# Splitting each step's side work into a part before and a part after the value products, with new bank, load and down-projection orders

A Trainium2 kernel in raw Bass, reviewed for correctness before it was run.

## The reference

~~~python
import numpy as np
import jax
import jax.numpy as jnp
def _softmax(x, axis=-1):
    return jax.nn.softmax(x, axis=axis)
def _gelu(x):
    return jax.nn.gelu(x, approximate=True)
def _silu(x):
    return jax.nn.silu(x)
def _sigmoid(x):
    return jax.nn.sigmoid(x)
def _layernorm(x, axis=-1, eps=1e-05):
    m = jnp.mean(x, axis=axis, keepdims=True)
    v = jnp.var(x, axis=axis, keepdims=True)
    return (x - m) / jnp.sqrt(v + eps)
def _scatter_add(tgt, idx, src, axis=0):
    return tgt.at[idx].add(src)
def _segment_sum(src, seg, n):
    return jax.ops.segment_sum(src, seg, n)
kernel_name = 'mk_seq_postln_d1_jaxref_r8_890d24'
def setup_inputs(seed: int=0):
    np.random.seed(seed)
    _w = jnp.asarray
    def _L0_attn_setup():
        import jax, jax.numpy as jnp
        import numpy as np
        B, S, HID = (2, 256, 256)
        NH, D_NOPE, D_ROPE, D_Q, D_V, LORA = (16, 128, 64, 192, 128, 64)
        SCALE = D_Q ** (-0.5)
        EPS = 1e-06
        def _rms_norm(x, weight, eps=EPS):
            xf = x.astype(jnp.float32)
            var = jnp.mean(xf * xf, axis=-1, keepdims=True)
            return (weight * (xf * jax.lax.rsqrt(var + eps))).astype(x.dtype)
        def _rotate_half(x):
            half = x.shape[-1] // 2
            return jnp.concatenate([-x[..., half:], x[..., :half]], axis=-1)
        key = jax.random.key(seed)
        ks = jax.random.split(key, 5)
        return {'hidden_states': jax.random.normal(ks[0], (B, S, HID), dtype=jnp.float32), 'Wq': jax.random.normal(ks[1], (NH * D_Q, HID), dtype=jnp.float32) * 0.02, 'Wkva': jax.random.normal(ks[2], (LORA + D_ROPE, HID), dtype=jnp.float32) * 0.02, 'kv_a_norm_weight': jnp.ones((LORA,), dtype=jnp.float32), 'Wkvb': jax.random.normal(ks[3], (NH * (D_NOPE + D_V), LORA), dtype=jnp.float32) * 0.02, 'Wo': jax.random.normal(ks[4], (HID, NH * D_V), dtype=jnp.float32) * 0.02, 'cos': jnp.ones((1, D_ROPE), dtype=jnp.float32), 'sin': jnp.zeros((1, D_ROPE), dtype=jnp.float32)}
    _L0_attn_in = _L0_attn_setup()
    def _L0_ffn_setup():
        import jax, jax.numpy as jnp
        import numpy as np
        DIM_IN = 256
        DIM_HIDDEN = 1024
        key = jax.random.key(seed)
        k_x, k_g, k_u, k_d = jax.random.split(key, 4)
        s_in = 1.0 / np.sqrt(DIM_IN)
        s_hid = 1.0 / np.sqrt(DIM_HIDDEN)
        x = jax.random.normal(k_x, (4, 256, DIM_IN), dtype=jnp.float32)
        w_gate = jax.random.uniform(k_g, (DIM_HIDDEN, DIM_IN), jnp.float32, -s_in, s_in)
        w_up = jax.random.uniform(k_u, (DIM_HIDDEN, DIM_IN), jnp.float32, -s_in, s_in)
        w_down = jax.random.uniform(k_d, (DIM_IN, DIM_HIDDEN), jnp.float32, -s_hid, s_hid)
        return {'x': x, 'w_gate': w_gate, 'w_up': w_up, 'w_down': w_down}
    _L0_ffn_in = _L0_ffn_setup()
    _d = {'L0_attn_hidden_states': _L0_attn_in['hidden_states'], 'L0_attn_Wq': _L0_attn_in['Wq'], 'L0_attn_Wkva': _L0_attn_in['Wkva'], 'L0_attn_kv_a_norm_weight': _L0_attn_in['kv_a_norm_weight'], 'L0_attn_Wkvb': _L0_attn_in['Wkvb'], 'L0_attn_Wo': _L0_attn_in['Wo'], 'L0_attn_cos': _L0_attn_in['cos'], 'L0_attn_sin': _L0_attn_in['sin'], 'L0_ffn_w_gate': _L0_ffn_in['w_gate'], 'L0_ffn_w_up': _L0_ffn_in['w_up'], 'L0_ffn_w_down': _L0_ffn_in['w_down']}
    _x0 = _d['L0_attn_hidden_states']
    _d['L0_attn_hidden_states'] = jax.random.normal(jax.random.fold_in(jax.random.key(seed), 1), (8, 256, 256), dtype=_x0.dtype)
    del _x0
    return _d
def reference(L0_attn_hidden_states, L0_attn_Wq, L0_attn_Wkva, L0_attn_kv_a_norm_weight, L0_attn_Wkvb, L0_attn_Wo, L0_attn_cos, L0_attn_sin, L0_ffn_w_gate, L0_ffn_w_up, L0_ffn_w_down):
    def _L0_attn_ref(hidden_states, Wq, Wkva, kv_a_norm_weight, Wkvb, Wo, cos, sin):
        import jax, jax.numpy as jnp
        import numpy as np
        B, S, HID = (2, 256, 256)
        NH, D_NOPE, D_ROPE, D_Q, D_V, LORA = (16, 128, 64, 192, 128, 64)
        SCALE = D_Q ** (-0.5)
        EPS = 1e-06
        def _rms_norm(x, weight, eps=EPS):
            xf = x.astype(jnp.float32)
            var = jnp.mean(xf * xf, axis=-1, keepdims=True)
            return (weight * (xf * jax.lax.rsqrt(var + eps))).astype(x.dtype)
        def _rotate_half(x):
            half = x.shape[-1] // 2
            return jnp.concatenate([-x[..., half:], x[..., :half]], axis=-1)
        b, s, _ = hidden_states.shape
        q = (hidden_states @ Wq.T).reshape(b, s, NH, D_Q).transpose(0, 2, 1, 3)
        q_nope, q_pe = (q[..., :D_NOPE], q[..., D_NOPE:])
        ckv = hidden_states @ Wkva.T
        compressed_kv, k_pe = (ckv[..., :LORA], ckv[..., LORA:])
        k_pe = k_pe.reshape(b, s, 1, D_ROPE).transpose(0, 2, 1, 3)
        kv = _rms_norm(compressed_kv, kv_a_norm_weight) @ Wkvb.T
        kv = kv.reshape(b, s, NH, D_NOPE + D_V).transpose(0, 2, 1, 3)
        k_nope, v = (kv[..., :D_NOPE], kv[..., D_NOPE:])
        q_pe = q_pe * cos + _rotate_half(q_pe) * sin
        k_pe = k_pe * cos + _rotate_half(k_pe) * sin
        q_full = jnp.concatenate([q_nope, q_pe], axis=-1)
        k_full = jnp.concatenate([k_nope, jnp.broadcast_to(k_pe, (b, NH, s, D_ROPE))], axis=-1)
        scores = jnp.einsum('bhqd,bhkd->bhqk', q_full, k_full) * SCALE
        causal = jnp.tril(jnp.ones((s, s), dtype=bool))
        scores = jnp.where(causal, scores, jnp.finfo(scores.dtype).min)
        attn = jax.nn.softmax(scores.astype(jnp.float32), axis=-1).astype(v.dtype)
        out = jnp.einsum('bhqk,bhkd->bhqd', attn, v)
        out = out.transpose(0, 2, 1, 3).reshape(b, s, NH * D_V)
        return out @ Wo.T
    def _L0_ffn_ref(x, w_gate, w_up, w_down):
        import jax, jax.numpy as jnp
        import numpy as np
        DIM_IN = 256
        DIM_HIDDEN = 1024
        gate = jnp.einsum('bsd,hd->bsh', x, w_gate)
        up = jnp.einsum('bsd,hd->bsh', x, w_up)
        gated = jax.nn.silu(gate) * up
        return jnp.einsum('bsh,dh->bsd', gated, w_down)
    x = L0_attn_hidden_states
    x = _layernorm(x + _L0_attn_ref(x, L0_attn_Wq, L0_attn_Wkva, L0_attn_kv_a_norm_weight, L0_attn_Wkvb, L0_attn_Wo, L0_attn_cos, L0_attn_sin), axis=-1)
    x = _layernorm(x + _L0_ffn_ref(x, L0_ffn_w_gate, L0_ffn_w_up, L0_ffn_w_down), axis=-1)
    return x
_drawn_inputs = setup_inputs
def setup_inputs(seed=0):
    import zlib
    import numpy as np
    out = dict(_drawn_inputs(seed))
    spreads = {'L0_attn_kv_a_norm_weight': (1.0, 0.6),
     'L0_attn_cos': (1.0, 0.6),
     'L0_attn_sin': (0.0, 0.8)}
    factors = {'L0_attn_Wq': 8.0}
    for name, (base, spread) in spreads.items():
        noise = np.random.default_rng([zlib.crc32(name.encode()), seed]).standard_normal(out[name].shape)
        drawn = base * np.exp(spread * noise) if base else spread * noise
        out[name] = jnp.asarray(drawn.astype(out[name].dtype))
    for name, factor in factors.items():
        out[name] = (out[name] * factor).astype(out[name].dtype)
    return out
~~~

## The kernel before

This version passed the check below.

Parts that the change does not touch are left out, as marked.

~~~python
from contextlib import ExitStack
import concourse.bass as bass
from concourse import mybir
from concourse.alu_op_type import AluOpType as ALU
F32 = mybir.dt.float32
F32R = mybir.dt.float32r
ACT = mybir.ActivationFunctionType
P = 128
NB, S, HID = 8, 256, 256
NH, NOPE, ROPE, DV, LORA = 16, 128, 64, 128, 64
DQ = NOPE + ROPE
FF = 1024
NT = S // P
NC = HID // P
NP = NH // 2
NJ = FF // P
SCALE = float(DQ) ** -0.5
RMS_EPS = 1e-6
LN_EPS = 1e-5
MASKED = -3.0e38
TOP = 3.4e38
SLOTS = 6
SLOT = 896
READERS = {"WKVA": ("dve",), "XT": ("act",), "CKV": ("act",), "A": ("act", "dve"), "KT": ("act", "dve"),
           "WOT": ("act",), "B": ("act", "dve"), "F": ("act", "dve"), "OUT": ("dve",), "X1T": ("act", "dve"),
           "GU": ("act", "dve"), "DN": ("dve",)}
PROLOGUE = [("XT", 0, "Y"), ("WKVA", 0, "G"), ("A", 0, "Y"), ("CKV", 0, "G"), ("A", 1, "Y"), ("KT", 0, "G"),
            ("A", 2, "Y")]
FIRST = [
    [("A", 3, "Y"), ("WOT", 0, "G")],
    [("B", 0, "G"), ("A", 4, "Y"), ("WOT", 1, "G")],
    [("B", 1, "G"), ("A", 5, "Y"), ("XT", 1, "G"), ("WOT", 2, "Y")],
    [("B", 2, "G"), ("A", 6, "Y"), ("CKV", 1, "G"), ("F", 0, "Y"), ("WOT", 3, "G")],
    [("CNORM", 1, None), ("B", 3, "Y"), ("A", 7, "G"), ("F", 1, "Y"), ("WOT", 4, "G")],
    [("XSPLIT", 1, None), ("B", 4, "Y"), ("F", 2, "G"), ("F", 3, "Y"), ("F", 4, "G"), ("WOT", 5, "Y")],
    [("KT", 1, "G"), ("B", 5, "Y"), ("F", 5, "G"), ("F", 6, "Y"), ("F", 7, "G"), ("WOT", 6, "Y")],
    [("B", 6, "G"), ("F", 8, "Y"), ("WOT", 7, "G"), ("F", 9, "Y"), ("F", 10, "G"), ("F", 11, "Y"), ("B", 7, "G")],
]
MIDDLE = [
    [("OUTA", 0, None)],
    [("OUTB", 0, None), ("OUT", 0, "G"), ("OUT", 1, "Y"), ("LN1SUM", 0, None)],
    [("XT", 1, "Y"), ("X1T", 0, "G"), ("CKV", 1, "Y"), ("GU", 0, "G")],
    [("CNORM", 1, None), ("GU", 1, "Y"), ("GU", 2, "G")],
    [("GU", 3, "Y"), ("GU", 4, "G")],
    [("XSPLIT", 1, None), ("GU", 5, "Y"), ("GU", 6, "G")],
    [("KT", 1, "Y"), ("GU", 7, "G"), ("DNA", 0, None)],
    [("DN", 0, "Y"), ("DN", 1, "G"), ("LN2SUM", 0, None)],
]
OF_NEXT = ("XT", "CKV", "CNORM", "XSPLIT", "KT")
LAST = [[e for e in step if e[0] not in OF_NEXT] for step in MIDDLE]
EARLY = ("GU", "DN")
EPILOGUE = [("OUTA", 0, None), ("OUTB", 0, None), ("OUT", 0, "S"), ("OUT", 1, "R"), ("LN1SUM", 0, None),
            ("X1T", 0, "G"), ("GU", 0, "Y"), ("GU", 1, "S"), ("GU", 2, "R"), ("GU", 3, "G"), ("GU", 4, "Y"),
            ("GU", 5, "S"), ("GU", 6, "R"), ("GU", 7, "G"), ("DNA", 0, None), ("DNA", 1, None), ("DN", 0, "Y"),
            ("DN", 1, "S"), ("LN2SUM", 0, None)]
AHEAD = {"middle": (4, 0), "last": (4, 0), "epilogue": (NJ - 1, NJ - 1)}
DEFERRED = ("A", "WOT", "B", "F", "GU", "LN2SUM")
LOADS = [e[:2] for e in PROLOGUE + [e for step in FIRST for e in step] if e[0] in "ABF"]
def layer(nc, x, wq, wkva, norm_w, wkvb, wo, cos, sin, w_gate, w_up, w_down, out):
    with ExitStack() as ctx:
        def sb(name, shape, dt=F32):
            return ctx.enter_context(nc.sbuf_tensor(name, shape, dt))
        def pb(name, shape):
            return ctx.enter_context(nc.psum_tensor(name, shape, F32))
        def sem(name):
            return ctx.enter_context(nc.semaphore(name))
        ident = sb("ident", [P, P])
        mask = sb("mask", [P, 2 * P])
        cosb = sb("cosb", [P, 2, ROPE])
        sinb = sb("sinb", [P, 2, ROPE])
# ... lines 71 to 80 left out
        wot = sb("wot", [P, 2, HID])
        b_hi = sb("b_hi", [P, NP, HID], F32R)
        b_lo = sb("b_lo", [P, NP, HID], F32R)
        ff_hi = [sb(f"{n}_hi", [P, NC, FF], F32R) for n in ("gate", "up")] + [sb("down_hi", [P, NJ, HID], F32R)]
        ff_lo = [sb(f"{n}_lo", [P, NC, FF], F32R) for n in ("gate", "up")] + [sb("down_lo", [P, NJ, HID], F32R)]
        x_in = sb("x_in", [P, NT, HID])
        x_res = sb("x_res", [P, NT, HID])
# ... lines 88 to 151 left out
        dve_passed, pool_passed = sem("dve_passed"), sem("pool_passed")
        gated, h_hi_ready, h_ready = sem("gated"), sem("h_hi_ready"), sem("h_ready")
        def plan():
            now = {("full", k): 0 for k in bank} | {(k, e): 0 for k in bank for e in ("act", "dve")}
            last_use = dict.fromkeys(bank)
            uses = {}
            def add(part, events, slope):
                for kind, arg, k in events:
                    if k is None:
                        continue
                    before = [(e, now[k, e]) for e in ("act", "dve")
                              if last_use[k] and e in READERS[last_use[k]]]
                    now["full", k] += 1
                    for e in READERS[kind]:
                        now[k, e] += 1
                    last_use[k] = kind
                    uses[part, kind, arg] = (k, before, now["full", k], {e: now[k, e] for e in READERS[kind]},
                                             {i: slope(i) for i in now})
            flat = [e for step in MIDDLE for e in step]
            add("prologue", PROLOGUE, lambda i: 0)
            add("first", [e for step in FIRST for e in step], lambda i: 0)
            start = dict(now)
            add("middle", flat, lambda i: 0)
            growth = {i: now[i] - start[i] for i in now}
            for key, use in uses.items():
                if key[0] == "middle":
                    use[4].update(growth)
            for i in now:
                now[i] = start[i] + growth[i] * (NB - 2)
            add("last", [e for step in LAST for e in step], lambda i: 0)
            add("epilogue", EPILOGUE, lambda i: 0)
            return uses
        uses = plan()
        class Use:
            def __init__(self, part, kind, arg, b):
                self.bank, self.before, self.filled, self.after, self.growth = uses[part, kind, arg]
                self.b = b
                self.ps = bank[self.bank]
            def value(self, count, i):
                grow = self.growth[i]
                return self.b * grow + (count - grow) if grow else count
            def wait_free(self, pe):
                for e, count in self.before:
# ... lines 195 to 200 left out
            def is_full(self):
                return full[self.bank]
            def read_by(self, e):
                return read[self.bank, e]
        def done(b, s, more=0):
            return b * NP + (s + 1 + more)
        def hold(eng, semaphore, count, passed):
            eng.wait_ge(semaphore, count)
            eng.sem_inc(passed, 1)
        def after(b, s, n):
            return (b, s + n) if s + n < NP else (b + 1, s + n - NP)
        def run(eng, prologue, step, epilogue):
            def steps(of, left=None):
                for b, s, events, part in of:
                    here = [(kind, arg, part, b) for kind, arg, _ in events]
                    leave = here[-1] if here[-1][0] in DEFERRED and (part, s) != ("last", NP - 1) else None
                    step(b, s, here[:-1] if leave else here, leave, left, part)
                    left = leave
                assert left is None
            prologue()
            steps([(0, s, FIRST[s], "first") for s in range(NP)] + [(1, 0, MIDDLE[0], "middle")])
            with eng.Fori(1, NB - 1) as b:
                steps([(b, s, MIDDLE[s], "middle") for s in range(1, NP)] + [(b + 1, 0, MIDDLE[0], "middle")])
            steps([(NB - 1, s, LAST[s], "last") for s in range(1, NP)])
            epilogue([(kind, arg, "epilogue", NB) for kind, arg, _ in EPILOGUE])
        def everything(events, leave):
            return events + [leave] * bool(leave)
        def follows(b, s, n):
            return not (isinstance(b, int) and b * NP + s + n >= NB * NP)
        a_of = {n: i for i, n in enumerate(LOADS)}
        def slot_of(kind, arg):
            return stage[:, a_of[kind, arg] % SLOTS, :], slot_loaded[a_of[kind, arg] % SLOTS]
        N_DMAS = {"A": 4, "B": 2, "F": 1}
        def slot_count(kind, arg):
            n = a_of[kind, arg]
            return 16 * sum(N_DMAS[k] for k, _ in LOADS[n % SLOTS:n + 1:SLOTS])
        block = ctx.enter_context(nc.Block())
        @block.sync
        def _(sp):
# ... lines 240 to 246 left out
            def load_weights(n):
                kind, i = LOADS[n]
                to, loaded = slot_of(kind, i)
                if n >= SLOTS:
                    k, j = LOADS[n - SLOTS]
                    part = "prologue" if ("prologue", k, j) in uses else "first"
                    Use(part, k, j, 0).wait_full(sp)
                if kind == "A":
# ... lines 255 to 272 left out
            for n in range(len(LOADS)):
                load_weights(n)
                if n == 1:
                    Use("prologue", "XT", 0, 0).wait_full(sp)
                    load_x(1)
                if n == 5:
                    load_res(0)
            Use("first", "XT", 1, 0).wait_full(sp)
            load_x(2)
            with sp.Fori(1, NB - 2) as b:
                Use("middle", "OUT", 1, b).wait_read(sp, "dve")
                load_res(b)
                Use("middle", "XT", 1, b).wait_full(sp)
                load_x(b + 2)
                store_y(b - 1)
            Use("middle", "OUT", 1, NB - 2).wait_read(sp, "dve")
            load_res(NB - 2)
            store_y(NB - 3)
            Use("last", "OUT", 1, NB - 1).wait_read(sp, "dve")
            load_res(NB - 1)
            store_y(NB - 2)
# ... lines 294 to 296 left out
        def _(pe):
# ... lines 298 to 328 left out
            def values(b, s):
                for h in range(2):
                    pe.wait_ge(pt_lo_ready[h], done(b, s))
                if s == 0:
                    pe.wait_ge(c_parts_ready, b + 1)
                if not (isinstance(b, int) and b == 0 and s == 0):
                    pe.wait_ge(o_sum_ready, done(b, s, -1))
                for k in range(NT):
                    cols = slice(0, S) if k == 0 else slice(S, S + P)
                    for pt in (pt_hi, pt_lo):
                        last = nc.tensor.matmul(o_ps[:, :, k * P:S], c_parts[:, k, :, :], pt[:, :, cols],
                                                start=(k == 0 and pt is pt_hi), stop=(k == 1 and pt is pt_lo))
                last.then_inc(o_done, 1)
            def project(b, part, pairs):
                for t in range(NT):
                    use = Use(part, "OUT", t, b)
                    for p in pairs:
                        if t == 0 and p == NP - 1:
                            pe.wait_ge(ot_ready, done(b - 1, NP - 1))
                        cols = slice(t * P, (t + 1) * P)
                        last = three(use.ps[:, 0:HID], ot_hi[:, p, cols], ot_lo[:, p, cols], b_hi[:, p, :],
                                     b_lo[:, p, :], p == 0, p == NP - 1)
                    if pairs[-1] == NP - 1:
                        last.then_inc(use.is_full, 1)
                    elif t == 1:
                        last.then_inc(out_half, 1)
            def down(ps, t, chunks):
                cols = slice(t * P, (t + 1) * P)
                for j in chunks:
                    last = three(ps[:, 0:HID], h_hi[:, j, cols], h_lo[:, j, cols], ff_hi[2][:, j, :],
                                 ff_lo[2][:, j, :], j == 0, j == NJ - 1)
                return last
            def event(kind, arg, part, b):
                if kind in ("CNORM", "XSPLIT", "LN1SUM", "LN2SUM", "OUT"):
                    return
                if kind == "OUTA":
                    for t in range(2):
                        Use(part, "OUT", t, b).wait_free(pe)
                    pe.wait_ge(ot_ready, done(b - 1, NP // 2 - 1))
                    project(b, part, range(0, NP // 2))
                    return
                if kind == "OUTB":
                    project(b, part, range(NP // 2, NP))
                    return
                if kind == "DNA":
                    use = Use(part, "DN", arg, b)
                    use.wait_free(pe)
                    pe.wait_ge(h_ready, (b - 1) * NJ + AHEAD[part][arg])
                    down(use.ps, arg, range(AHEAD[part][arg]))
                    return
                use = Use(part, kind, arg, b)
                ps = use.ps
                if kind != "DN" or AHEAD[part][arg] == 0:
                    use.wait_free(pe)
                if kind == "XT":
                    nb = b + arg
                    pe.wait_ge(x_in_loaded, (nb + 1) * 16)
                    if part == "prologue":
                        pe.wait_ge(ident_ready, 1)
                    for c in range(NC):
                        for t in range(NT):
                            last = nc.tensor.transpose(ps[:, c * S + t * P:c * S + (t + 1) * P],
                                                       x_in[:, t, c * P:(c + 1) * P], ident[:, :])
                elif kind == "WKVA":
                    pe.wait_ge(wkva_loaded, 16)
                    pe.wait_ge(rope_ready, 2)
                    for c in range(NC):
                        last = nc.tensor.matmul(ps[:, c * P:(c + 1) * P], wkva_raw[:, c * P:(c + 1) * P],
                                                kfold[:, :, :], start=True, stop=True)
                elif kind == "CKV":
                    if part == "prologue":
                        Use(part, "WKVA", 0, 0).wait_read(pe, "dve")
                    for t in range(NT):
                        for c in range(NC):
                            last = nc.tensor.matmul(ps[:, t * P:(t + 1) * P], xt[:, c, t * P:(t + 1) * P],
                                                    wkvat[:, c, :], start=(c == 0), stop=(c == NC - 1))
                elif kind == "KT":
                    pe.wait_ge(c_ready, b + arg + 1)
                    for t in range(NT):
# ... lines 408 to 430 left out
                elif kind == "F":
                    w, loaded = slot_of("F", arg)
                    pe.wait_ge(loaded, slot_count("F", arg))
                    for j in range(2):
                        for c in range(2):
                            at = c * 256 + j * P if arg < 8 else j * 256 + c * P
                            src = j * 256 + c * P if arg < 8 else c * 256 + j * P
                            last = nc.tensor.transpose(ps[:, at:at + P], w[:, src:src + P], ident[:, :])
                elif kind == "X1T":
                    pe.wait_ge(x1_ready, b)
                    for c in range(NC):
                        for t in range(NT):
                            last = nc.tensor.transpose(ps[:, c * S + t * P:c * S + (t + 1) * P],
                                                       x1[:, t, c * P:(c + 1) * P], ident[:, :])
                elif kind == "GU":
                    if arg == 0:
                        Use(part, "X1T", 0, b).wait_read(pe, "dve")
                    cols = slice(arg * P, (arg + 1) * P)
                    for g in range(2):
                        for c in range(NC):
                            last = three(ps[:, g * S:(g + 1) * S], ff_hi[g][:, c, cols], ff_lo[g][:, c, cols],
                                         x1t_hi[:, c, :], x1t_lo[:, c, :], c == 0, c == NC - 1)
                elif kind == "DN":
                    pe.wait_ge(h_ready, b * NJ)
                    last = down(ps, arg, range(AHEAD[part][arg], NJ))
                last.then_inc(use.is_full, 1)
            def prologue():
                for kind, arg in (("XT", 0), ("WKVA", 0), ("A", 0), ("CKV", 0), ("A", 1)):
                    event(kind, arg, "prologue", 0)
                queries(0, 0)
                event("KT", 0, "prologue", 0)
                event("A", 2, "prologue", 0)
                Use("prologue", "KT", 0, 0).wait_read(pe, "dve")
                scores(0, 0)
                queries(0, 1)
            def step(b, s, events, leave, left, part):
                transposes(b, s)
                if follows(b, s, 1):
                    if s == NP - 1:
                        Use(part, "KT", 1, b).wait_read(pe, "dve")
                    scores(*after(b, s, 1))
                if follows(b, s, 2):
                    queries(*after(b, s, 2))
                early = [] if follows(b, s, 2) else [e for e in everything(events, leave) if e[0] in EARLY]
                for e in early:
                    event(*e)
                values(b, s)
                for e in everything(events, leave):
                    if e not in early:
                        event(*e)
            def epilogue(events):
                for e in events:
                    event(*e)
            run(pe, prologue, step, epilogue)
        @block.scalar
        def _(act):
            def copy(to, of):
                return nc.scalar.activation(to, of, ACT.Copy)
            def pt_high(b, s, h):
                act.wait_ge(t_done[h], done(b, s))
                copy(pt_hi[:, h, :], t_ps[h][:, 0:3 * P]).then_inc(pt_hi_ready[h], 1)
            def q_parts(b, s):
# ... lines 493 to 502 left out
            def o_low_half(b, s):
                act.wait_ge(o_done, done(b, s))
                copy(o_low[:, :, :], o_ps[LORA:P, :, :]).then_inc(o_low_ready, 1)
            def event(kind, arg, part, b):
                if kind == "XSPLIT":
                    if part != "prologue":
                        act.wait_ge(q_done, done(b, NP - 1))
                    copy(xt_hi[:, :, :], xt[:, :, :]).then_inc(xt_hi_ready, 1)
                    return
                if kind not in READERS or "act" not in READERS[kind]:
                    return
                use = Use(part, kind, arg, b)
                ps = use.ps
                use.wait_full(act)
                if kind == "XT":
                    last = copy(xt[:, :, :], ps[:, :])
                elif kind == "CKV":
                    copy(ckv[:, :, :], ps[:, 0:NT * P]).then_inc(use.read_by("act"), 1)
                    use.wait_read(act, "act")
                    for t in range(NT):
                        last = nc.scalar.activation(squares[:, t, :], ckv[:, t, 0:LORA], ACT.Square,
# ... lines 524 to 539 left out
                elif kind == "F":
                    which, jj = divmod(arg, 4)
                    if which < 2:
                        last = copy(ff_hi[which][:, :, jj * 256:(jj + 1) * 256],
                                    ps[:, :].rearrange("p (c j) -> p c j", c=2))
                    else:
                        last = copy(ff_hi[2][:, 2 * jj:2 * jj + 2, :], ps[:, :])
                elif kind == "X1T":
                    last = copy(x1t_hi[:, :, :], ps[:, :])
                elif kind == "GU":
                    if arg >= 2:
                        Use(part, "GU", arg - 2, b).wait_read(act, "dve")
                    last = nc.scalar.activation(act_g[:, arg % 2, :], ps[:, 0:S], ACT.Tanh, scale=0.5)
                last.then_inc(use.read_by("act"), 1)
            def prologue():
                act.dma_start(x_in[:, :, :], x[0].rearrange("(t p) c -> p t c", p=P)).then_inc(x_in_loaded, 16)
# ... lines 556 to 559 left out
                act.dma_start(normw[:, :], norm_w.rearrange("(a n) -> a n", a=1).partition_broadcast(P))\
                   .then_inc(small_loaded, 16)
                event("XT", 0, "prologue", 0)
                Use("prologue", "XT", 0, 0).wait_read(act, "act")
                event("XSPLIT", 0, "prologue", 0)
                for kind, arg in (("A", 0), ("CKV", 0), ("A", 1)):
                    event(kind, arg, "prologue", 0)
                q_parts(0, 0)
                event("KT", 0, "prologue", 0)
                event("A", 2, "prologue", 0)
                for h in range(2):
                    exps(0, 0, h)
                q_parts(0, 1)
            def step(b, s, events, leave, left, part):
                for h in range(2):
                    pt_high(b, s, h)
                if follows(b, s, 1):
                    for h in range(2):
                        exps(*after(b, s, 1), h)
                if follows(b, s, 2):
                    q_parts(*after(b, s, 2))
                o_low_half(b, s)
                for e in everything(events, leave):
                    event(*e)
            def epilogue(events):
                for e in events:
                    event(*e)
            run(act, prologue, step, epilogue)
        @block.vector
        def _(dve):
            tt, stt = nc.vector.tensor_tensor, nc.vector.scalar_tensor_tensor
            def low(to, of, high):
                return tt(to, of, high.bitcast(F32), ALU.subtract)
            def pt_low(b, s, h):
                dve.wait_ge(pt_hi_ready[h], done(b, s))
                low(pt_lo[:, h, :], t_ps[h][:, 0:3 * P], pt_hi[:, h, :]).then_inc(pt_lo_ready[h], 1)
            def maxima(b, s, h):
                hold(dve, s_done[h], done(b, s), dve_passed)
                for t, cols in ((0, slice(0, P)), (1, slice(P, 3 * P))):
                    last = nc.vector.tensor_tensor_reduce(
                        out=prob[:, h, cols], in0=s_ps[h][:, cols], in1=mask[:, (1 - t) * P:2 * P], scale=-SCALE,
                        scalar=TOP, op0=ALU.add, op1=ALU.min, accum_out=nmax[:, h, t:t + 1])
                last.then_inc(max_ready[h], 1)
            def row_reciprocals(b, s, h):
# ... lines 604 to 608 left out
            def o_add(b, s):
                dve.wait_ge(o_low_ready, done(b, s))
                if not (isinstance(b, int) and b == 0 and s == 0):
                    dve.wait_ge(ot_ready, done(b, s, -1))
                for h in range(2):
                    last = tt(o_sum[h * LORA:(h + 1) * LORA, :], o_ps[0:LORA, h, :], o_low[:, h, :], ALU.add)
                last.then_inc(o_sum_ready, 1)
            def ln_sum(n, residual, banks):
                for t, use in enumerate(banks):
                    use.wait_full(dve)
                    tt(res[:, t, :], use.ps[:, 0:HID], residual[:, t, :], ALU.add).then_inc(use.read_by("dve"), 1)
                    use.wait_read(dve, "dve")
                    last = nc.vector.bn_stats(stats[:, t, :], res[:, t, :])
                last.then_inc(ln_chain, 1)
# ... lines 623 to 626 left out
                dve.wait_ge(ln_chain, n * 2 + 2)
                nc.vector.tensor_scalar(vareps[:, :], moments[:, :, 1], LN_EPS, None, ALU.add).then_inc(vareps_ready, 1)
            def ln_scale(n, to, ready):
                dve.wait_ge(rstd_ready, n + 1)
# ... lines 631 to 633 left out
                last.then_inc(ready, 1)
            def ln2_scale(f):
                dve.wait_ge(y_free, f * 16 + 16)
                ln_scale(f * 2 + 1, y, y_ready)
            def event(kind, arg, part, b):
                if kind == "XSPLIT":
                    dve.wait_ge(xt_hi_ready, b + arg + 1)
# ... lines 641 to 663 left out
                if kind == "WKVA":
                    use.wait_full(dve)
                    last = nc.vector.tensor_copy(wkvat[:, :, :], ps[:, 0:NC * P])
                else:
                    use.wait_read(dve, "act")
                if kind == "KT":
                    last = low(kt_lo[:, :], ps[:, 0:S], kt_hi[:, :])
# ... lines 671 to 679 left out
                elif kind == "F":
# ... lines 681 to 685 left out
                    else:
                        last = low(ff_lo[2][:, 2 * jj:2 * jj + 2, :], ps[:, :].rearrange("p (j c) -> p j c", j=2),
                                   ff_hi[2][:, 2 * jj:2 * jj + 2, :])
                elif kind == "X1T":
                    last = low(x1t_lo[:, :, :], ps[:, :].rearrange("p (c s) -> p c s", c=NC), x1t_hi[:, :, :])
                elif kind == "GU":
                    i = arg % 2
                    stt(act_g[:, i, :], act_g[:, i, :], 1.0, ps[:, 0:S], ALU.add, ALU.mult).then_inc(gated, 1)
                    dve.wait_ge(gated, (b - 1) * NJ + (arg + 1))
                    if arg >= 2:
                        dve.wait_ge(h_ready, (b - 1) * NJ + (arg - 1))
                    last = stt(h_sum[:, i, :], act_g[:, i, :], 0.5, ps[:, S:2 * S], ALU.mult, ALU.mult)
                last.then_inc(use.read_by("dve"), 1)
            def prologue():
                dve.wait_ge(small_loaded, 16 * 5)
# ... lines 701 to 705 left out
                dve.wait_ge(rope_chain, 2)
                tt(ropet[:, :, :], rot[:, :, :], cosb[:, :, :], ALU.add).then_inc(rope_ready, 1)
                nc.vector.tensor_copy(kfold[:, 0, :], ident[:, 0:LORA])
                dve.wait_ge(rope_ready, 1)
                nc.vector.tensor_copy(kfold[:, 1, :], ropet[:, 1, :]).then_inc(rope_ready, 1)
                event("WKVA", 0, "prologue", 0)
                for kind, arg in (("XSPLIT", 0), ("A", 0), ("CKV", 0), ("CNORM", 0), ("A", 1)):
                    event(kind, arg, "prologue", 0)
                q_low(0, 0)
                event("KT", 0, "prologue", 0)
                event("A", 2, "prologue", 0)
                dve.wait_ge(mask_ready, 1)
                for h in range(2):
                    maxima(0, 0, h)
                for h in range(2):
                    row_reciprocals(0, 0, h)
                q_low(0, 1)
            def step(b, s, events, leave, left, part):
                for h in range(2):
                    pt_low(b, s, h)
                if follows(b, s, 1):
                    for h in range(2):
                        maxima(*after(b, s, 1), h)
                if left:
                    event(*left)
                if s == 2 and part != "first":
                    ln_scale((b - 1) * 2, x1, x1_ready)
                if follows(b, s, 1):
                    for h in range(2):
                        row_reciprocals(*after(b, s, 1), h)
                if follows(b, s, 2):
                    q_low(*after(b, s, 2))
                o_add(b, s)
                if left and left[0] == "LN2SUM":
                    ln2_scale(b - 2)
                for e in events:
                    event(*e)
            def epilogue(events):
                ln2_scale(NB - 2)
                for e in events:
                    event(*e)
                    if e[0] == "LN1SUM":
                        ln_scale((NB - 1) * 2, x1, x1_ready)
                ln2_scale(NB - 1)
            run(dve, prologue, step, epilogue)
        @block.gpsimd
        def _(pool):
            def keep(to, of):
                return nc.gpsimd.tensor_scalar(to, of, 1.0, 1.0, ALU.mult, ALU.mult)
            def normalise(b, s, h):
                hold(pool, rrow_ready[h], done(b, s), pool_passed)
# ... lines 757 to 760 left out
            def o_split(b, s):
                pool.wait_ge(o_sum_ready, done(b, s))
                if not (isinstance(b, int) and b == 0):
                    if s == 0:
                        pool.wait_ge(out_half, b)
                    if s == NP // 2:
                        Use("middle", "OUT", 1, b).wait_full(pool)
                pool.sem_inc(pool_passed, 1)
                keep(ot_hi[:, s, :], o_sum[:, :]).then_inc(ot_hi_ready, 1)
# ... lines 770 to 772 left out
            def c_split(nb):
                pool.wait_ge(c_ready, nb + 1)
                if not isinstance(nb, int) or nb > 0:
                    pool.wait_ge(o_done, nb * NP)
                pool.sem_inc(pool_passed, 1)
                keep(c_parts[:, :, 0, :], ckv[:, :, 0:LORA]).then_inc(c_hi_ready, 1)
                pool.wait_ge(c_hi_ready, nb + 1)
                nc.gpsimd.tensor_tensor(c_parts[:, :, 1, :], ckv[:, :, 0:LORA], c_parts[:, :, 0, :].bitcast(F32),
                                        ALU.subtract).then_inc(c_parts_ready, 1)
            def event(kind, arg, part, b):
                if kind == "CKV":
                    pool.wait_ge(msq_ready, b + arg + 1)
                    nc.gpsimd.tensor_tensor(rms[:, :], msq[:, :], mhalf[:, :], ALU.pow).then_inc(rms_ready, 1)
                elif kind in ("LN1SUM", "LN2SUM"):
                    n = (b - 1) * 2 + (kind == "LN2SUM")
                    pool.wait_ge(vareps_ready, n + 1)
                    nc.gpsimd.tensor_tensor(rstd[:, :], vareps[:, :], mhalf[:, :], ALU.pow).then_inc(rstd_ready, 1)
                elif kind == "GU":
                    Use(part, kind, arg, b).wait_read(pool, "dve")
                    pool.sem_inc(pool_passed, 1)
                    keep(h_hi[:, arg, :], h_sum[:, arg % 2, :]).then_inc(h_hi_ready, 1)
                    pool.wait_ge(h_hi_ready, (b - 1) * NJ + (arg + 1))
                    nc.gpsimd.tensor_tensor(h_lo[:, arg, :], h_sum[:, arg % 2, :], h_hi[:, arg, :].bitcast(F32),
                                            ALU.subtract).then_inc(h_ready, 1)
            def prologue():
                nc.gpsimd.memset(ident[:, :], 0.0).then_inc(zeroed, 1)
# ... lines 799 to 805 left out
                half = ROPE // 2
                for k, (sign, base) in enumerate(((-1.0, -half), (1.0, 0))):
                    v = rot[:, :, k * half:(k + 1) * half]
                    nc.gpsimd.affine_select(out=v, in_=v, compare_op=ALU.not_equal, fill=sign, base=base,
                                            pattern=[[-ROPE, 2], [-1, half]], channel_multiplier=1)\
                        .then_inc(rot_ready, 1)
                nc.gpsimd.affine_select(out=mask[:, P:2 * P], in_=mask[:, P:2 * P], compare_op=ALU.is_ge, fill=MASKED,
                                        base=0, pattern=[[-1, P]], channel_multiplier=1).then_inc(mask_ready, 1)
                event("CKV", 0, "prologue", 0)
                c_split(0)
                for h in range(2):
                    normalise(0, 0, h)
            def step(b, s, events, leave, left, part):
                if left and left[0] == "LN2SUM":
                    event(*left)
                if follows(b, s, 1):
                    for h in range(2):
                        normalise(*after(b, s, 1), h)
                if left and left[0] != "LN2SUM":
                    event(*left)
                if s == NP - 1 and follows(b, s, 1):
                    c_split(b + 1)
                o_split(b, s)
                for e in events:
                    event(*e)
            def epilogue(events):
                for e in events:
                    event(*e)
            run(pool, prologue, step, epilogue)
_INS = ["L0_attn_hidden_states", "L0_attn_Wq", "L0_attn_Wkva", "L0_attn_kv_a_norm_weight", "L0_attn_Wkvb",
        "L0_attn_Wo", "L0_attn_cos", "L0_attn_sin", "L0_ffn_w_gate", "L0_ffn_w_up", "L0_ffn_w_down"]
def kernel(**inputs):
    import numpy as _np
    import concourse.bacc as _bacc
    from concourse import mybir as _mybir
    from concourse.bass_utils import run_bass_kernel_spmd as _run
    nc = _bacc.Bacc("TRN2", target_bir_lowering=False, num_devices=1)
    arrays, args = {}, []
    for name in _INS:
        a = _np.ascontiguousarray(inputs[name])
        arrays[f"in_{name}_dram"] = a
        args.append(nc.dram_tensor(f"in_{name}_dram", a.shape, _mybir.dt.from_np(a.dtype), kind="ExternalInput").ap())
    out = nc.dram_tensor("out_dram", (NB, S, HID), _mybir.dt.float32, kind="ExternalOutput").ap()
    layer(nc, *args, out)
    return _run(nc, [arrays], core_ids=[0]).results[0]["out_dram"]
~~~

## The change

Each attention step carries side work for the neighbouring batch: projections, feed-forward chunks and weight preparation. The change splits that work into an `ahead` list, issued before `values(b, s)`, and a `behind` list, issued after it, so TensorE has independent matmuls while it waits for the low halves of the probabilities. The down projection becomes one pass whose first half waits for each hidden chunk separately. LN2SUM is no longer deferred, and the last batch's DN 0 moves in front of `values`.

~~~diff
--- before.py
+++ after.py
@@ -26,37 +26,42 @@
            "GU": ("act", "dve"), "DN": ("dve",)}
 PROLOGUE = [("XT", 0, "Y"), ("WKVA", 0, "G"), ("A", 0, "Y"), ("CKV", 0, "G"), ("A", 1, "Y"), ("KT", 0, "G"),
             ("A", 2, "Y")]
 FIRST = [
-    [("A", 3, "Y"), ("WOT", 0, "G")],
-    [("B", 0, "G"), ("A", 4, "Y"), ("WOT", 1, "G")],
-    [("B", 1, "G"), ("A", 5, "Y"), ("XT", 1, "G"), ("WOT", 2, "Y")],
-    [("B", 2, "G"), ("A", 6, "Y"), ("CKV", 1, "G"), ("F", 0, "Y"), ("WOT", 3, "G")],
-    [("CNORM", 1, None), ("B", 3, "Y"), ("A", 7, "G"), ("F", 1, "Y"), ("WOT", 4, "G")],
-    [("XSPLIT", 1, None), ("B", 4, "Y"), ("F", 2, "G"), ("F", 3, "Y"), ("F", 4, "G"), ("WOT", 5, "Y")],
-    [("KT", 1, "G"), ("B", 5, "Y"), ("F", 5, "G"), ("F", 6, "Y"), ("F", 7, "G"), ("WOT", 6, "Y")],
-    [("B", 6, "G"), ("F", 8, "Y"), ("WOT", 7, "G"), ("F", 9, "Y"), ("F", 10, "G"), ("F", 11, "Y"), ("B", 7, "G")],
+    ([("WOT", 0, "G"), ("A", 3, "Y")], [("F", 0, "G"), ("B", 0, "Y")]),
+    ([("WOT", 1, "G"), ("A", 4, "Y")], [("F", 1, "G"), ("B", 1, "Y")]),
+    ([("WOT", 2, "G"), ("A", 5, "Y")], [("XT", 1, "G"), ("B", 2, "Y"), ("F", 2, "G")]),
+    ([("WOT", 3, "Y"), ("A", 6, "G")], [("CKV", 1, "Y"), ("B", 3, "G"), ("F", 3, "Y")]),
+    ([("WOT", 4, "G"), ("A", 7, "Y")], [("CNORM", 1, None), ("F", 4, "G"), ("B", 4, "Y"), ("F", 5, "G")]),
+    ([("WOT", 5, "Y"), ("F", 6, "G")], [("XSPLIT", 1, None), ("B", 5, "Y"), ("F", 7, "G")]),
+    ([("WOT", 6, "Y"), ("KT", 1, "G")], [("B", 6, "Y"), ("F", 8, "G"), ("F", 9, "Y")]),
+    ([("WOT", 7, "G"), ("F", 10, "Y")], [("B", 7, "G"), ("F", 11, "Y")]),
 ]
 MIDDLE = [
-    [("OUTA", 0, None)],
-    [("OUTB", 0, None), ("OUT", 0, "G"), ("OUT", 1, "Y"), ("LN1SUM", 0, None)],
-    [("XT", 1, "Y"), ("X1T", 0, "G"), ("CKV", 1, "Y"), ("GU", 0, "G")],
-    [("CNORM", 1, None), ("GU", 1, "Y"), ("GU", 2, "G")],
-    [("GU", 3, "Y"), ("GU", 4, "G")],
-    [("XSPLIT", 1, None), ("GU", 5, "Y"), ("GU", 6, "G")],
-    [("KT", 1, "Y"), ("GU", 7, "G"), ("DNA", 0, None)],
-    [("DN", 0, "Y"), ("DN", 1, "G"), ("LN2SUM", 0, None)],
+    ([], [("OUTA", 0, None)]),
+    ([("OUTB", 0, None), ("OUT", 0, "G"), ("OUT", 1, "Y")], [("LN1SUM", 0, None)]),
+    ([("XT", 1, "Y")], [("X1T", 0, "G"), ("CKV", 1, "Y")]),
+    ([("GU", 0, "G")], [("CNORM", 1, None), ("GU", 1, "Y"), ("GU", 2, "G")]),
+    ([("GU", 3, "Y")], [("GU", 4, "G"), ("GU", 5, "Y")]),
+    ([("GU", 6, "G")], [("XSPLIT", 1, None), ("GU", 7, "Y")]),
+    ([("KT", 1, "G")], [("DN", 0, "Y")]),
+    ([("DN", 1, "G")], [("LN2SUM", 0, None)]),
 ]
 OF_NEXT = ("XT", "CKV", "CNORM", "XSPLIT", "KT")
-LAST = [[e for e in step if e[0] not in OF_NEXT] for step in MIDDLE]
-EARLY = ("GU", "DN")
+def in_last(s, ahead, behind):
+    if s == NP - 2:
+        ahead, behind = ahead + behind, []
+    return tuple([e for e in events if e[0] not in OF_NEXT] for events in (ahead, behind))
+LAST = [in_last(s, *events) for s, events in enumerate(MIDDLE)]
 EPILOGUE = [("OUTA", 0, None), ("OUTB", 0, None), ("OUT", 0, "S"), ("OUT", 1, "R"), ("LN1SUM", 0, None),
             ("X1T", 0, "G"), ("GU", 0, "Y"), ("GU", 1, "S"), ("GU", 2, "R"), ("GU", 3, "G"), ("GU", 4, "Y"),
             ("GU", 5, "S"), ("GU", 6, "R"), ("GU", 7, "G"), ("DNA", 0, None), ("DNA", 1, None), ("DN", 0, "Y"),
             ("DN", 1, "S"), ("LN2SUM", 0, None)]
-AHEAD = {"middle": (4, 0), "last": (4, 0), "epilogue": (NJ - 1, NJ - 1)}
-DEFERRED = ("A", "WOT", "B", "F", "GU", "LN2SUM")
-LOADS = [e[:2] for e in PROLOGUE + [e for step in FIRST for e in step] if e[0] in "ABF"]
+AHEAD = {"middle": 0, "last": 0, "epilogue": NJ - 1}
+def in_order(steps):
+    return [e for ahead, behind in steps for e in ahead + behind]
+DEFERRED = ("A", "WOT", "B", "F", "GU")
+LOADS = [e[:2] for e in PROLOGUE + in_order(FIRST) if e[0] in "ABF"]
 def layer(nc, x, wq, wkva, norm_w, wkvb, wo, cos, sin, w_gate, w_up, w_down, out):
     with ExitStack() as ctx:
         def sb(name, shape, dt=F32):
             return ctx.enter_context(nc.sbuf_tensor(name, shape, dt))
@@ -166,20 +171,19 @@
                         now[k, e] += 1
                     last_use[k] = kind
                     uses[part, kind, arg] = (k, before, now["full", k], {e: now[k, e] for e in READERS[kind]},
                                              {i: slope(i) for i in now})
-            flat = [e for step in MIDDLE for e in step]
             add("prologue", PROLOGUE, lambda i: 0)
-            add("first", [e for step in FIRST for e in step], lambda i: 0)
+            add("first", in_order(FIRST), lambda i: 0)
             start = dict(now)
-            add("middle", flat, lambda i: 0)
+            add("middle", in_order(MIDDLE), lambda i: 0)
             growth = {i: now[i] - start[i] for i in now}
             for key, use in uses.items():
                 if key[0] == "middle":
                     use[4].update(growth)
             for i in now:
                 now[i] = start[i] + growth[i] * (NB - 2)
-            add("last", [e for step in LAST for e in step], lambda i: 0)
+            add("last", in_order(LAST), lambda i: 0)
             add("epilogue", EPILOGUE, lambda i: 0)
             return uses
         uses = plan()
         class Use:
@@ -211,21 +215,21 @@
             return (b, s + n) if s + n < NP else (b + 1, s + n - NP)
         def run(eng, prologue, step, epilogue):
             def steps(of, left=None):
                 for b, s, events, part in of:
-                    here = [(kind, arg, part, b) for kind, arg, _ in events]
-                    leave = here[-1] if here[-1][0] in DEFERRED and (part, s) != ("last", NP - 1) else None
-                    step(b, s, here[:-1] if leave else here, leave, left, part)
+                    ahead, behind = ([(kind, arg, part, b) for kind, arg, _ in some] for some in events)
+                    leave = behind.pop() if behind and behind[-1][0] in DEFERRED else None
+                    step(b, s, ahead, behind, leave, left, part)
                     left = leave
                 assert left is None
             prologue()
             steps([(0, s, FIRST[s], "first") for s in range(NP)] + [(1, 0, MIDDLE[0], "middle")])
             with eng.Fori(1, NB - 1) as b:
                 steps([(b, s, MIDDLE[s], "middle") for s in range(1, NP)] + [(b + 1, 0, MIDDLE[0], "middle")])
             steps([(NB - 1, s, LAST[s], "last") for s in range(1, NP)])
             epilogue([(kind, arg, "epilogue", NB) for kind, arg, _ in EPILOGUE])
-        def everything(events, leave):
-            return events + [leave] * bool(leave)
+        def with_last(behind, leave):
+            return behind + [leave] * bool(leave)
         def follows(b, s, n):
             return not (isinstance(b, int) and b * NP + s + n >= NB * NP)
         a_of = {n: i for i, n in enumerate(LOADS)}
         def slot_of(kind, arg):
@@ -351,11 +355,13 @@
                     if pairs[-1] == NP - 1:
                         last.then_inc(use.is_full, 1)
                     elif t == 1:
                         last.then_inc(out_half, 1)
-            def down(ps, t, chunks):
+            def down(b, ps, t, chunks):
                 cols = slice(t * P, (t + 1) * P)
                 for j in chunks:
+                    if t == 0:
+                        pe.wait_ge(h_ready, (b - 1) * NJ + (j + 1))
                     last = three(ps[:, 0:HID], h_hi[:, j, cols], h_lo[:, j, cols], ff_hi[2][:, j, :],
                                  ff_lo[2][:, j, :], j == 0, j == NJ - 1)
                 return last
             def event(kind, arg, part, b):
@@ -372,14 +378,13 @@
                     return
                 if kind == "DNA":
                     use = Use(part, "DN", arg, b)
                     use.wait_free(pe)
-                    pe.wait_ge(h_ready, (b - 1) * NJ + AHEAD[part][arg])
-                    down(use.ps, arg, range(AHEAD[part][arg]))
+                    down(b, use.ps, arg, range(AHEAD[part]))
                     return
                 use = Use(part, kind, arg, b)
                 ps = use.ps
-                if kind != "DN" or AHEAD[part][arg] == 0:
+                if kind != "DN" or AHEAD[part] == 0:
                     use.wait_free(pe)
                 if kind == "XT":
                     nb = b + arg
                     pe.wait_ge(x_in_loaded, (nb + 1) * 16)
@@ -450,10 +455,9 @@
                         for c in range(NC):
                             last = three(ps[:, g * S:(g + 1) * S], ff_hi[g][:, c, cols], ff_lo[g][:, c, cols],
                                          x1t_hi[:, c, :], x1t_lo[:, c, :], c == 0, c == NC - 1)
                 elif kind == "DN":
-                    pe.wait_ge(h_ready, b * NJ)
-                    last = down(ps, arg, range(AHEAD[part][arg], NJ))
+                    last = down(b, ps, arg, range(AHEAD[part], NJ))
                 last.then_inc(use.is_full, 1)
             def prologue():
                 for kind, arg in (("XT", 0), ("WKVA", 0), ("A", 0), ("CKV", 0), ("A", 1)):
                     event(kind, arg, "prologue", 0)
@@ -462,23 +466,21 @@
                 event("A", 2, "prologue", 0)
                 Use("prologue", "KT", 0, 0).wait_read(pe, "dve")
                 scores(0, 0)
                 queries(0, 1)
-            def step(b, s, events, leave, left, part):
+            def step(b, s, ahead, behind, leave, left, part):
                 transposes(b, s)
                 if follows(b, s, 1):
                     if s == NP - 1:
                         Use(part, "KT", 1, b).wait_read(pe, "dve")
                     scores(*after(b, s, 1))
                 if follows(b, s, 2):
                     queries(*after(b, s, 2))
-                early = [] if follows(b, s, 2) else [e for e in everything(events, leave) if e[0] in EARLY]
-                for e in early:
+                for e in ahead:
                     event(*e)
                 values(b, s)
-                for e in everything(events, leave):
-                    if e not in early:
-                        event(*e)
+                for e in with_last(behind, leave):
+                    event(*e)
             def epilogue(events):
                 for e in events:
                     event(*e)
             run(pe, prologue, step, epilogue)
@@ -569,18 +571,20 @@
                 event("A", 2, "prologue", 0)
                 for h in range(2):
                     exps(0, 0, h)
                 q_parts(0, 1)
-            def step(b, s, events, leave, left, part):
+            def step(b, s, ahead, behind, leave, left, part):
                 for h in range(2):
                     pt_high(b, s, h)
                 if follows(b, s, 1):
                     for h in range(2):
                         exps(*after(b, s, 1), h)
                 if follows(b, s, 2):
                     q_parts(*after(b, s, 2))
+                for e in ahead:
+                    event(*e)
                 o_low_half(b, s)
-                for e in everything(events, leave):
+                for e in with_last(behind, leave):
                     event(*e)
             def epilogue(events):
                 for e in events:
                     event(*e)
@@ -719,27 +723,29 @@
                     maxima(0, 0, h)
                 for h in range(2):
                     row_reciprocals(0, 0, h)
                 q_low(0, 1)
-            def step(b, s, events, leave, left, part):
+            def step(b, s, ahead, behind, leave, left, part):
                 for h in range(2):
                     pt_low(b, s, h)
                 if follows(b, s, 1):
                     for h in range(2):
                         maxima(*after(b, s, 1), h)
                 if left:
                     event(*left)
+                if s == 0 and not isinstance(b, int):
+                    ln2_scale(b - 2)
                 if s == 2 and part != "first":
                     ln_scale((b - 1) * 2, x1, x1_ready)
                 if follows(b, s, 1):
                     for h in range(2):
                         row_reciprocals(*after(b, s, 1), h)
                 if follows(b, s, 2):
                     q_low(*after(b, s, 2))
+                for e in ahead:
+                    event(*e)
                 o_add(b, s)
-                if left and left[0] == "LN2SUM":
-                    ln2_scale(b - 2)
-                for e in events:
+                for e in behind:
                     event(*e)
             def epilogue(events):
                 ln2_scale(NB - 2)
                 for e in events:
@@ -814,20 +820,20 @@
                 event("CKV", 0, "prologue", 0)
                 c_split(0)
                 for h in range(2):
                     normalise(0, 0, h)
-            def step(b, s, events, leave, left, part):
-                if left and left[0] == "LN2SUM":
-                    event(*left)
+            def step(b, s, ahead, behind, leave, left, part):
                 if follows(b, s, 1):
                     for h in range(2):
                         normalise(*after(b, s, 1), h)
-                if left and left[0] != "LN2SUM":
+                if left:
                     event(*left)
                 if s == NP - 1 and follows(b, s, 1):
                     c_split(b + 1)
+                for e in ahead:
+                    event(*e)
                 o_split(b, s)
-                for e in events:
+                for e in behind:
                     event(*e)
             def epilogue(events):
                 for e in events:
                     event(*e)
~~~

## The check

The check is the build for the chip, then a run in the instruction-level simulator with its race detector on. The run must end, and the outputs must be finite and agree with the reference within bounds. The ways it can end:

A. it passes
B. a data race: two accesses to the same memory (SBUF, PSUM or DRAM) that nothing orders, a PSUM bank conflict among them
C. a semaphore race: a wait that different increments can meet, or an increment or clear that is not ordered with a wait and can change what the wait sees
D. deadlock or hang: instructions wait on each other for ever, whether the build finds the cycle, the simulator stops, or the run times out
E. NaN or inf turns up in an output or on the way
F. wrong values: finite, but they differ from the reference by more than the check allows
G. a read of memory that was never written or still holds another tile's data, or an access out of bounds
H. the build refuses the kernel: no space, an operand or instruction that the hardware rules do not allow, or a check of the builder such as low-precision accumulation
I. the chip stops the program with an error

## The review, before the run

**Bank order.** `plan()` walks `in_order`. PE and ACT run `ahead`, then `behind` plus `leave`. DVE and Pool run `left`, `ahead`, `behind`. Every engine therefore meets banks Y and G in plan order. FIRST still ends with B 7 on G and F 11 on Y. MIDDLE still ends with DN 0 on Y and DN 1 on G. The loop's `before` and `growth` counts stay valid.

**Weight slots.** LOADS is now A0 A1 A2 A3 F0 B0 A4 F1 B1 and so on, 28 entries. WOT 1 needs B1 (index 8), which waits for A2. WOT 4 needs B4 (17), which waits for F2 from step 2. WOT 7 needs B7 (26), which waits for B5 from step 5. No cycle. `wot` still alternates WOT p, B p.

**Deferral.** Leaves are B0, B1, F2, F3, F5, F7, F9, F11 in FIRST and GU2, GU5, GU7 afterwards. The loop enters and ends with `left` None. GU runs 0 to 7 in order on all engines.

**Deadlock.**
- DVE GU3 (ahead, step 4) needs Pool's GU1 from step 3.
- DVE GU5 (left, step 5) needs GU3 from step 4.
- LAST's DN 0, ahead in step 6, needs `h_ready` 56. Pool produces it from `left` GU7, which needs only `scores(7,7)` and earlier work.

None of these waits on a later `values`.

**LN2.** `ln2_scale(b - 2)` runs only at symbolic s == 0, giving f = 0 to 5. The epilogue does 6 and 7. `res`, `vareps` and `rstd` keep their alternation.

**KT ahead in step 6.** It follows `scores(b, 7)` on PE, so overwriting `kt_hi` and `kt_lo` is safe. CKV still follows a bank wait covering XT's copy: F 2 on G in FIRST, Y itself in MIDDLE.

**Attention output, `ot_hi`/`ot_lo`: the least trusted place.** Pool writes pair s in `o_split`; PE reads it in `project`. OUTB covers pairs 4 to 7, but waits only under `if t == 0 and p == NP - 1`. Pairs 4, 5 and 6 depend on some earlier wait.

In MIDDLE this holds. `values(b, 0)` waited for `o_sum_ready` of (b-1, 7). That `o_add` had waited for `ot_ready` of (b-1, 6), so pairs up to 6 are covered.

In the epilogue, OUTA and OUTB follow `values(7, 7)` directly:
- That call waits for `o_sum_ready` ≥ 63, meaning `o_add(7, 6)`.
- `o_add(7, 6)` waited for `ot_ready` ≥ 62, so only pairs up to 5 are known written.
- OUTA waits for `ot_ready` ≥ 60.
- Pair 6 needs 63. The next wait, for 64, comes after pair 6's first matmuls have been issued.

Before the change another path covered it. GU 7 sat in LAST[6]'s ordinary events, so Pool ran it after `o_split(7, 6)`. DN 0 at (7, 7) waited for `h_ready` ≥ 56, which implied that split was complete.

Now GU 7 is LAST[5]'s leave. Pool runs it under `if left:` before `o_split(7, 6)`. PE also takes its `h_ready` 56 wait before `values(7, 6)`, so it cannot imply a split that depends on that result.

No other PE wait fills the gap. `transposes(7, 7)` depends on `normalise(7, 7)`, which precedes the split on Pool. DN 1 waits for GU 6's readers. `pt_lo_ready` comes from DVE after `o_add(7, 6)`. OUT on S and R has no earlier planned use, so `wait_free` adds nothing.

The write of `ot_hi[:, 6, :]` and `ot_lo[:, 6, :]` and its epilogue read are therefore unordered. In time, four value matmuls, 24 for OUTA and six for pairs 4 and 5 probably let the split finish first, so values may well be right. A detector that follows ordering should still report it.

**Numerics.** Products and accumulation order are unchanged. The epilogue's DN split is seven chunks plus one, with start and stop on j = 0 and 7.

Chances: A 20%, B 70%, C 3%, D 3%, E 0.5%, F 1.5%, G 1%, H 1%, I 0%.
Forecast: B.

## The result

The version failed with a data race.

~~~text
RaceCondition: Single-core race (core 0)
READ(ot_hi) without proper synchronization with prior op WRITE(ot_hi) which is Pool instruction #544, but this READ is only synchronized with Pool instructions through #543.
Prior Instruction I-4276 :  PL TensorScalarPtr out=[dt.float32r@ot_hi_set+1536:[[2048, 128], [1, 256]]] in=[dt.float32@o_sum_set:[[256, 128], [1, 256]], 1, 1] op0=AluOpType.mult reverse0=False op1=AluOpType.mult reverse1=False apply_transpose=False is_tensor_scalar_addr=False is_scalar_tensor_tensor=False is_tensor_tensor_scan=False negate_second_output=False  update:S[ot_hi_ready]++1
Current Instruction I-1955 :  PE Matmult out=[dt.float32@s_ps0_set:[[512, 128], [1, 256]]] in=[dt.float32r@b_hi_set+1536:[[2048, 128], [1, 256]], dt.float32r@ot_hi_set+1536:[[2048, 128], [1, 128]]] start_tensor_calc=False stop_tensor_calc=False tile_size=(128, 128) tile_position=(0, 0) 
~~~

## The repair

A later version passed the same check. Against the failing version:

~~~diff
--- before.py
+++ after.py
@@ -341,20 +341,20 @@
                     cols = slice(0, S) if k == 0 else slice(S, S + P)
                     for pt in (pt_hi, pt_lo):
                         last = nc.tensor.matmul(o_ps[:, :, k * P:S], c_parts[:, k, :, :], pt[:, :, cols],
                                                 start=(k == 0 and pt is pt_hi), stop=(k == 1 and pt is pt_lo))
                 last.then_inc(o_done, 1)
             def project(b, part, pairs):
                 for t in range(NT):
                     use = Use(part, "OUT", t, b)
                     for p in pairs:
-                        if t == 0 and p == NP - 1:
-                            pe.wait_ge(ot_ready, done(b - 1, NP - 1))
+                        if t == 0 and p >= NP // 2:
+                            pe.wait_ge(ot_ready, done(b - 1, p))
                         cols = slice(t * P, (t + 1) * P)
                         last = three(use.ps[:, 0:HID], ot_hi[:, p, cols], ot_lo[:, p, cols], b_hi[:, p, :],
                                      b_lo[:, p, :], p == 0, p == NP - 1)
                     if pairs[-1] == NP - 1:
                         last.then_inc(use.is_full, 1)
                     elif t == 1:
                         last.then_inc(out_half, 1)
             def down(b, ps, t, chunks):
                 cols = slice(t * P, (t + 1) * P)
~~~

## Why

**Locating the instructions.** The message names a read of `ot_hi` at element 1536. A row of that tensor is 2048 elements, eight pairs of 256, so 1536 is the start of pair 6. The other operand, `b_hi_set+1536`, is pair 6 as well.

The output is `s_ps0`, and only EPILOGUE puts OUT 0 on bank S (`("OUT", 0, "S")`). MIDDLE puts it on G. So the reader is pair 6, t = 0, of OUTB in the epilogue, where b = 8. The prior instruction writes pair 6 and updates `ot_hi_ready`, as `keep(ot_hi[:, s, :], o_sum[:, :])` in `o_split` does. For the batch that the epilogue projects, that is `o_split(7, 6)`.

**The missing wait.** `done(b, s)` is 8b + s + 1, so pair 6 of batch 7 needs `ot_ready` ≥ 63. In the printed code, TensorE's tightest bounds on `ot_ready` around the read are these:

- OUTA waits for `done(b - 1, NP // 2 - 1)`, which is 60.
- `values(7, 7)` waits for `o_sum_ready` ≥ 63, that is, for `o_add(7, 6)`. That add waited for `ot_ready` ≥ 62, which covers pairs up to 5.
- The wait for 64 stands under `if t == 0 and p == NP - 1:`, after pair 6's first matmuls.

This guard is the same before and after the change. The earlier version was ordered by another path. In old MIDDLE[6], GU 7 was not last, so Pool ran it in `events`, after `o_split(b, s)`. DN 0 and DN 1 in step (7, 7) waited for `h_ready` ≥ 56. That increment comes from GU 7 on Pool, behind `o_split(7, 6)` in Pool's order, so pair 6 was covered.

The change makes GU 7 the leave of step 5. Pool now runs it under `if left:` in step 6, before `o_split(7, 6)`. `h_ready` 56 therefore says nothing of that split. `in_last` also moves DN 0 into step 6's `ahead`, so TensorE takes the wait before `values(7, 6)`, on whose result the split depends. Moving GU 7 is enough by itself to lose the order.

The message's "only synchronized with Pool instructions through #543" fits this. By the printed code, the last Pool work ordered with TensorE is GU 7's, just before the split. What #543 is has not been printed.

MIDDLE is still ordered. `values(b, 0)` waits for `o_add(b-1, 7)`, which waited for the split of pair 6.

**The repair.** `if t == 0 and p >= NP // 2:` with `pe.wait_ge(ot_ready, done(b - 1, p))` makes OUTB wait for 61, 62, 63 and 64 in the epilogue, each before its pair's first read. The wait for 63 is the one that cures the race. The wait for 64 was there already. Those for 61 and 62 were implied by `values(7, 7)`, but make the guard independent of that chain. The second row tile follows on the same engine. This is a real order between producer and consumer, not a way round the checker.

**Not settled.** The lines that raise `ot_ready` are left out. That it follows both `ot_hi` and `ot_lo` is read from its use and from the repaired version passing. The report names `ot_hi` only; `ot_lo` of pair 6 had the same gap by the code. Whether any value came out wrong is not shown.

## On a chip

It could do harm: the Trainium skill, "Trainium Architecture — The Big Picture", says engines run in parallel and are ordered only through semaphores, so a late split by Pool would let TensorE read pair 6's old or half-written bytes and give wrong output for the last batch. TensorE has OUTA's matmuls and those of pairs 4 and 5 to issue first, so the bytes may usually arrive in time; no run on a chip is shown.

## The review in hindsight

The review forecast B and named the tensor, the pair, the batch and the wait that came too late. The deciding step was "GU 7 is LAST[5]'s leave. Pool runs it under `if left:` before `o_split(7, 6)`." It came from asking what the old version's `h_ready` wait had implied beyond its own purpose, and then placing the same wait in the new order on both engines.

The review also separated the loop from the epilogue with numbers: 62 covers pair 5, 63 is needed for pair 6, and `values(b, 0)` supplies the extra step in MIDDLE. It closed the other candidate paths one by one: `transposes(7, 7)`, DN 1's bank wait, `pt_lo_ready`, and OUT on banks with no earlier use in `plan()`. The report's offset of 1536 and its output on `s_ps0` match that account. Its remark that values may well be right is neither confirmed nor refuted.

## What to carry to other kernels

When work moves earlier or later in an engine's program, list what each wait on its semaphore also proved about the instructions in front of it, and check that each of those facts is still proved elsewhere. Do the count separately for the last trip and the epilogue, because a step that follows in the loop may supply an order that is missing at the end. A wait placed on the last element of a range covers the elements before it only if it is issued before they are read; waiting for each element's own count, as the repair does, does not lean on waits made for other purposes, though it still needs the producer to raise that count in element order and after all of the element's writes.
